# First hand-synchronised five-engine version of the DLRM tower: gathers, two CIN layers over 128 pipelined chunks, and the top MLP

A Trainium2 kernel in raw Bass, reviewed for correctness before it was run.

## The reference

~~~python
import numpy as np
import jax
import jax.numpy as jnp
def _softmax(x, axis=-1):
    return jax.nn.softmax(x, axis=axis)
def _gelu(x):
    return jax.nn.gelu(x, approximate=True)
def _silu(x):
    return jax.nn.silu(x)
def _sigmoid(x):
    return jax.nn.sigmoid(x)
def _layernorm(x, axis=-1, eps=1e-05):
    m = jnp.mean(x, axis=axis, keepdims=True)
    v = jnp.var(x, axis=axis, keepdims=True)
    return (x - m) / jnp.sqrt(v + eps)
def _scatter_add(tgt, idx, src, axis=0):
    return tgt.at[idx].add(src)
def _segment_sum(src, seg, n):
    return jax.ops.segment_sum(src, seg, n)
kernel_name = 'mk_dlrm_tower_d1_rec_r8_3f83d3'
def setup_inputs(seed: int=0):
    np.random.seed(seed)
    _w = jnp.asarray
    def _rec_inputs():
        import jax
        import jax.numpy as jnp
        _tk = jax.random.key(seed)
        dense_ctx = jax.random.normal(jax.random.fold_in(_tk, 190), (1024, 16), jnp.float32)
        ids = jnp.stack([jax.random.randint(jax.random.fold_in(_tk, 200 + f), (1024,), 0, v, jnp.int32) for f, v in enumerate([12500, 125000, 125000, 1250, 1250, 125000, 1000, 1250, 12500, 12500, 12500, 1000, 1250, 1250, 1250, 12500, 1000, 1000, 1250, 1000, 1000, 1000, 1000, 1250, 12500, 1250, 1250, 12500, 1250, 1250, 1000, 1000])], axis=1)
        tbl_0 = 0.05 * jax.random.normal(jax.random.fold_in(_tk, 500 + 0), (12500, 64), jnp.float32)
        tbl_1 = 0.05 * jax.random.normal(jax.random.fold_in(_tk, 500 + 1), (125000, 64), jnp.float32)
        tbl_2 = 0.05 * jax.random.normal(jax.random.fold_in(_tk, 500 + 2), (125000, 64), jnp.float32)
        tbl_3 = 0.05 * jax.random.normal(jax.random.fold_in(_tk, 500 + 3), (1250, 64), jnp.float32)
        tbl_4 = 0.05 * jax.random.normal(jax.random.fold_in(_tk, 500 + 4), (1250, 64), jnp.float32)
        tbl_5 = 0.05 * jax.random.normal(jax.random.fold_in(_tk, 500 + 5), (125000, 64), jnp.float32)
        tbl_6 = 0.05 * jax.random.normal(jax.random.fold_in(_tk, 500 + 6), (1000, 64), jnp.float32)
        tbl_7 = 0.05 * jax.random.normal(jax.random.fold_in(_tk, 500 + 7), (1250, 64), jnp.float32)
        tbl_8 = 0.05 * jax.random.normal(jax.random.fold_in(_tk, 500 + 8), (12500, 64), jnp.float32)
        tbl_9 = 0.05 * jax.random.normal(jax.random.fold_in(_tk, 500 + 9), (12500, 64), jnp.float32)
        tbl_10 = 0.05 * jax.random.normal(jax.random.fold_in(_tk, 500 + 10), (12500, 64), jnp.float32)
        tbl_11 = 0.05 * jax.random.normal(jax.random.fold_in(_tk, 500 + 11), (1000, 64), jnp.float32)
        tbl_12 = 0.05 * jax.random.normal(jax.random.fold_in(_tk, 500 + 12), (1250, 64), jnp.float32)
        tbl_13 = 0.05 * jax.random.normal(jax.random.fold_in(_tk, 500 + 13), (1250, 64), jnp.float32)
        tbl_14 = 0.05 * jax.random.normal(jax.random.fold_in(_tk, 500 + 14), (1250, 64), jnp.float32)
        tbl_15 = 0.05 * jax.random.normal(jax.random.fold_in(_tk, 500 + 15), (12500, 64), jnp.float32)
        tbl_16 = 0.05 * jax.random.normal(jax.random.fold_in(_tk, 500 + 16), (1000, 64), jnp.float32)
        tbl_17 = 0.05 * jax.random.normal(jax.random.fold_in(_tk, 500 + 17), (1000, 64), jnp.float32)
        tbl_18 = 0.05 * jax.random.normal(jax.random.fold_in(_tk, 500 + 18), (1250, 64), jnp.float32)
        tbl_19 = 0.05 * jax.random.normal(jax.random.fold_in(_tk, 500 + 19), (1000, 64), jnp.float32)
        tbl_20 = 0.05 * jax.random.normal(jax.random.fold_in(_tk, 500 + 20), (1000, 64), jnp.float32)
        tbl_21 = 0.05 * jax.random.normal(jax.random.fold_in(_tk, 500 + 21), (1000, 64), jnp.float32)
        tbl_22 = 0.05 * jax.random.normal(jax.random.fold_in(_tk, 500 + 22), (1000, 64), jnp.float32)
        tbl_23 = 0.05 * jax.random.normal(jax.random.fold_in(_tk, 500 + 23), (1250, 64), jnp.float32)
        tbl_24 = 0.05 * jax.random.normal(jax.random.fold_in(_tk, 500 + 24), (12500, 64), jnp.float32)
        tbl_25 = 0.05 * jax.random.normal(jax.random.fold_in(_tk, 500 + 25), (1250, 64), jnp.float32)
        tbl_26 = 0.05 * jax.random.normal(jax.random.fold_in(_tk, 500 + 26), (1250, 64), jnp.float32)
        tbl_27 = 0.05 * jax.random.normal(jax.random.fold_in(_tk, 500 + 27), (12500, 64), jnp.float32)
        tbl_28 = 0.05 * jax.random.normal(jax.random.fold_in(_tk, 500 + 28), (1250, 64), jnp.float32)
        tbl_29 = 0.05 * jax.random.normal(jax.random.fold_in(_tk, 500 + 29), (1250, 64), jnp.float32)
        tbl_30 = 0.05 * jax.random.normal(jax.random.fold_in(_tk, 500 + 30), (1000, 64), jnp.float32)
        tbl_31 = 0.05 * jax.random.normal(jax.random.fold_in(_tk, 500 + 31), (1000, 64), jnp.float32)
        _rk = jax.random.fold_in(_tk, 7)
        W_top1 = 0.0693375 * jax.random.normal(jax.random.fold_in(_tk, 801), (208, 512), jnp.float32)
        W_top2 = 0.0441942 * jax.random.normal(jax.random.fold_in(_tk, 802), (512, 256), jnp.float32)
        W_top3 = 0.0625 * jax.random.normal(jax.random.fold_in(_tk, 803), (256, 1), jnp.float32)
        b_top1 = jnp.zeros((512,), jnp.float32)
        b_top2 = jnp.zeros((256,), jnp.float32)
        return (dense_ctx, ids, tbl_0, tbl_1, tbl_2, tbl_3, tbl_4, tbl_5, tbl_6, tbl_7, tbl_8, tbl_9, tbl_10, tbl_11, tbl_12, tbl_13, tbl_14, tbl_15, tbl_16, tbl_17, tbl_18, tbl_19, tbl_20, tbl_21, tbl_22, tbl_23, tbl_24, tbl_25, tbl_26, tbl_27, tbl_28, tbl_29, tbl_30, tbl_31, W_top1, b_top1, W_top2, b_top2, W_top3)
    dense_ctx, ids, tbl_0, tbl_1, tbl_2, tbl_3, tbl_4, tbl_5, tbl_6, tbl_7, tbl_8, tbl_9, tbl_10, tbl_11, tbl_12, tbl_13, tbl_14, tbl_15, tbl_16, tbl_17, tbl_18, tbl_19, tbl_20, tbl_21, tbl_22, tbl_23, tbl_24, tbl_25, tbl_26, tbl_27, tbl_28, tbl_29, tbl_30, tbl_31, W_top1, b_top1, W_top2, b_top2, W_top3 = _rec_inputs()
    def _L0_rec_setup():
        import jax, jax.numpy as jnp
        import numpy as np
        F0 = 32
        D = 64
        B = 256
        def _cin_layer(h, h0, W, b):
            Hn = h.shape[1]
            Mn = h0.shape[1]
            Wr = W.reshape(W.shape[0], Hn, Mn)
            x = jnp.einsum('bhd,bmd,ohm->bod', h, h0, Wr) + b[None, :, None]
            return jax.nn.relu(x)
        key = jax.random.key(seed)
        k1, k2, k3 = jax.random.split(key, 3)
        inputs = jax.random.normal(k1, (B, F0, D), dtype=jnp.float32)
        W1 = jax.random.normal(k2, (128, F0 * F0), dtype=jnp.float32) * (1.0 / np.sqrt(F0 * F0))
        b1 = jnp.zeros((128,), dtype=jnp.float32)
        W2 = jax.random.normal(k3, (128, 64 * F0), dtype=jnp.float32) * (1.0 / np.sqrt(64 * F0))
        b2 = jnp.zeros((128,), dtype=jnp.float32)
        return {'inputs': inputs, 'W1': W1, 'b1': b1, 'W2': W2, 'b2': b2}
    _L0_rec_all = _L0_rec_setup()
    _L0_rec_in = {k: v for k, v in _L0_rec_all.items() if k in ('W1', 'b1', 'W2', 'b2')}
    del _L0_rec_all
    return {'dense_ctx': dense_ctx, 'ids': ids, 'tbl_0': tbl_0, 'tbl_1': tbl_1, 'tbl_2': tbl_2, 'tbl_3': tbl_3, 'tbl_4': tbl_4, 'tbl_5': tbl_5, 'tbl_6': tbl_6, 'tbl_7': tbl_7, 'tbl_8': tbl_8, 'tbl_9': tbl_9, 'tbl_10': tbl_10, 'tbl_11': tbl_11, 'tbl_12': tbl_12, 'tbl_13': tbl_13, 'tbl_14': tbl_14, 'tbl_15': tbl_15, 'tbl_16': tbl_16, 'tbl_17': tbl_17, 'tbl_18': tbl_18, 'tbl_19': tbl_19, 'tbl_20': tbl_20, 'tbl_21': tbl_21, 'tbl_22': tbl_22, 'tbl_23': tbl_23, 'tbl_24': tbl_24, 'tbl_25': tbl_25, 'tbl_26': tbl_26, 'tbl_27': tbl_27, 'tbl_28': tbl_28, 'tbl_29': tbl_29, 'tbl_30': tbl_30, 'tbl_31': tbl_31, 'W_top1': W_top1, 'b_top1': b_top1, 'W_top2': W_top2, 'b_top2': b_top2, 'W_top3': W_top3, 'L0_rec_W1': _L0_rec_in['W1'], 'L0_rec_b1': _L0_rec_in['b1'], 'L0_rec_W2': _L0_rec_in['W2'], 'L0_rec_b2': _L0_rec_in['b2']}
def reference(dense_ctx, ids, tbl_0, tbl_1, tbl_2, tbl_3, tbl_4, tbl_5, tbl_6, tbl_7, tbl_8, tbl_9, tbl_10, tbl_11, tbl_12, tbl_13, tbl_14, tbl_15, tbl_16, tbl_17, tbl_18, tbl_19, tbl_20, tbl_21, tbl_22, tbl_23, tbl_24, tbl_25, tbl_26, tbl_27, tbl_28, tbl_29, tbl_30, tbl_31, W_top1, b_top1, W_top2, b_top2, W_top3, L0_rec_W1, L0_rec_b1, L0_rec_W2, L0_rec_b2):
    import jax
    import jax.numpy as jnp
    def _L0_rec_ref(inputs, W1, b1, W2, b2):
        import jax, jax.numpy as jnp
        import numpy as np
        F0 = 32
        D = 64
        B = 256
        def _cin_layer(h, h0, W, b):
            Hn = h.shape[1]
            Mn = h0.shape[1]
            Wr = W.reshape(W.shape[0], Hn, Mn)
            x = jnp.einsum('bhd,bmd,ohm->bod', h, h0, Wr) + b[None, :, None]
            return jax.nn.relu(x)
        h0 = inputs
        x1 = _cin_layer(h0, h0, W1, b1)
        next_hidden = x1[:, :64]
        direct1 = x1[:, 64:]
        direct2 = _cin_layer(next_hidden, h0, W2, b2)
        result = jnp.concatenate([direct1, direct2], axis=1)
        return jnp.sum(result, axis=-1)
    e = jnp.stack([tbl_0[ids[:, 0]], tbl_1[ids[:, 1]], tbl_2[ids[:, 2]], tbl_3[ids[:, 3]], tbl_4[ids[:, 4]], tbl_5[ids[:, 5]], tbl_6[ids[:, 6]], tbl_7[ids[:, 7]], tbl_8[ids[:, 8]], tbl_9[ids[:, 9]], tbl_10[ids[:, 10]], tbl_11[ids[:, 11]], tbl_12[ids[:, 12]], tbl_13[ids[:, 13]], tbl_14[ids[:, 14]], tbl_15[ids[:, 15]], tbl_16[ids[:, 16]], tbl_17[ids[:, 17]], tbl_18[ids[:, 18]], tbl_19[ids[:, 19]], tbl_20[ids[:, 20]], tbl_21[ids[:, 21]], tbl_22[ids[:, 22]], tbl_23[ids[:, 23]], tbl_24[ids[:, 24]], tbl_25[ids[:, 25]], tbl_26[ids[:, 26]], tbl_27[ids[:, 27]], tbl_28[ids[:, 28]], tbl_29[ids[:, 29]], tbl_30[ids[:, 30]], tbl_31[ids[:, 31]]], axis=1)
    z = _L0_rec_ref(e, L0_rec_W1, L0_rec_b1, L0_rec_W2, L0_rec_b2)
    z = z.reshape(z.shape[0], -1)
    h = jnp.concatenate([z, dense_ctx], axis=1)
    h = jnp.maximum(h @ W_top1 + b_top1, 0.0)
    h = jnp.maximum(h @ W_top2 + b_top2, 0.0)
    y = h @ W_top3
    return y
_drawn_inputs = setup_inputs
def setup_inputs(seed=0):
    import zlib
    import numpy as np
    out = dict(_drawn_inputs(seed))
    spreads = {'b_top1': (0.0, 2.0),
     'b_top2': (0.0, 2.0),
     'L0_rec_b1': (0.0, 0.318),
     'L0_rec_b2': (0.0, 0.714)}
    factors = {'tbl_0': 8.0,
     'tbl_1': 8.0,
     'tbl_2': 8.0,
     'tbl_3': 8.0,
     'tbl_4': 8.0,
     'tbl_5': 8.0,
     'tbl_6': 8.0,
     'tbl_7': 8.0,
     'tbl_8': 8.0,
     'tbl_9': 8.0,
     'tbl_10': 8.0,
     'tbl_11': 8.0,
     'tbl_12': 8.0,
     'tbl_13': 8.0,
     'tbl_14': 8.0,
     'tbl_15': 8.0,
     'tbl_16': 8.0,
     'tbl_17': 8.0,
     'tbl_18': 8.0,
     'tbl_19': 8.0,
     'tbl_20': 8.0,
     'tbl_21': 8.0,
     'tbl_22': 8.0,
     'tbl_23': 8.0,
     'tbl_24': 8.0,
     'tbl_25': 8.0,
     'tbl_26': 8.0,
     'tbl_27': 8.0,
     'tbl_28': 8.0,
     'tbl_29': 8.0,
     'tbl_30': 8.0,
     'tbl_31': 8.0,
     'L0_rec_W1': 8.0,
     'L0_rec_W2': 8.0,
     'dense_ctx': 8.0}
    for name, (base, spread) in spreads.items():
        noise = np.random.default_rng([zlib.crc32(name.encode()), seed]).standard_normal(out[name].shape)
        drawn = base * np.exp(spread * noise) if base else spread * noise
        out[name] = jnp.asarray(drawn.astype(out[name].dtype))
    for name, factor in factors.items():
        out[name] = (out[name] * factor).astype(out[name].dtype)
    return out
~~~

## The kernel

A first version; none has passed the check yet.

The kernel gathers 32 embedding fields for 1024 rows, then walks 128 chunks of four embedding columns by 128 rows through two CIN layers and sums the results over the embedding dimension. Each chunk is split into three bf16 parts, transposed on the tensor engine and rebuilt as rotated fp32 copies by 0/1 selection matmuls, so that VectorE forms pairwise products lane by lane and TensorE contracts them with weights rearranged on the host. The first layer uses symmetry to halve its products. A ten-slot product ring, double-buffered stacks and accumulators, and absolute semaphore counts keep TensorE, ScalarE and VectorE overlapped, with a three-layer MLP at the end.

~~~python
from contextlib import ExitStack
import concourse.bass as bass
from concourse import mybir
F32 = mybir.dt.float32
BF16 = mybir.dt.bfloat16
I32 = mybir.dt.int32
U32 = mybir.dt.uint32
ALU = mybir.AluOpType
ACT = mybir.ActivationFunctionType
AX_X = mybir.AxisListType.X
P = 128
FIELDS = 32
D = 64
NB = 1024
TILES = NB // P
DD = 4
N = DD * P
PER_TILE = D // DD
CHUNKS = TILES * PER_TILE
HID = 64
CIN = 128
DENSE = 16
TOP1, TOP2 = 512, 256
PARTS = 3
YS, XS = 4, 4
BETA = (31, 30, 16, 13)
B16 = 2
RING = 10
L2G = 4
PER = 3 * L2G + YS + 1 + L2G
MT1, MT2 = TOP1 // P, TOP2 // P
HALF = 512
def first_product(c):
    return c * PER + YS + 1
def dlrm_tower(nc, dense, ids, tables, W_top1, b_top1, W_top2, b_top2, W_top3,
               W1a, W1b, b1, W2, b2, identity, select, out):
    with ExitStack() as ctx:
        def sb(name, shape, dt=F32):
            return ctx.enter_context(nc.sbuf_tensor(name, shape, dt))
        def sem(name):
            return ctx.enter_context(nc.semaphore(name))
        idx = sb("idx", [P, TILES, FIELDS], I32)
        emb = sb("emb", [P, FIELDS, TILES * D])
        ident = sb("ident", [P, P])
        sel32 = sb("sel32", [PARTS * FIELDS, YS + 1, P])
        sel = sb("sel", [PARTS * FIELDS, YS + 1, P], BF16)
        identb = sb("identb", [P, P], BF16)
        w1t = sb("w1t", [P, YS + 1, CIN])
        w2t = sb("w2t", [P, YS * XS, CIN])
        w1s = sb("w1s", [P, YS, CIN])
        bias1 = sb("bias1", [P, 1])
        bias2 = sb("bias2", [P, 1])
        parts = sb("parts", [P, DD, PARTS, FIELDS], BF16)
        rest = sb("rest", [P, DD, FIELDS])
        stack = sb("stack", [PARTS * FIELDS, 2, N], BF16)
        bsb = sb("bsb", [P, 2, N])
        work = sb("work", [P, (RING + 2 * XS) * N])
        prod = work[:, 0:RING * N].rearrange("p (r n) -> p r n", n=N)
        xr = work[:, RING * N:].rearrange("p (c a n) -> p c a n", c=2, a=XS)
        p16 = sb("p16", [P, N])
        d1 = sb("d1", [P, N])
        d2 = sb("d2", [P, N])
        z1 = sb("z1", [P, TILES * N])
        z2 = sb("z2", [P, TILES * N])
        za = sb("za", [P, NB])
        zb = sb("zb", [P, NB])
        wt1 = sb("wt1", [P, 2, TOP1])
        wt2 = sb("wt2", [P, MT1, TOP2])
        wt3 = sb("wt3", [P, MT2])
        bt1 = sb("bt1", [P, MT1])
        bt2 = sb("bt2", [P, MT2])
        ysb = sb("ysb", [1, NB])
        flat = emb[:, :, :].rearrange("p f n -> p (f n)")
        h1 = flat[:, 0:MT1 * NB].rearrange("p (m n) -> p m n", m=MT1)
        h2 = flat[:, MT1 * NB:(MT1 + MT2) * NB].rearrange("p (m n) -> p m n", m=MT2)
        ybank = ctx.enter_context(nc.psum_tensor("ybank", [P, YS + 1, N], F32))
        misc = ctx.enter_context(nc.psum_tensor("misc", [P, N], F32))
        acc2 = ctx.enter_context(nc.psum_tensor("acc2", [P, 2, N], F32))
        misc_b = misc[:, :].bitcast(BF16)
        def ytile(j, parity):
            return ybank[:, YS if j == 0 and parity else j, :]
        s_idx = sem("s_idx")
        s_const = sem("s_const")
        s_w = sem("s_w")
        s_top = sem("s_top")
        s_gath = [sem(f"s_gath{t}") for t in range(TILES)]
        s_rows = sem("s_rows")
        s_zero = sem("s_zero")
        s_cast = sem("s_cast")
        s_w1 = sem("s_w1")
        s_hi = sem("s_hi")
        s_rest = sem("s_rest")
        s_mid = sem("s_mid")
        s_parts = sem("s_parts")
        s_tp = sem("s_tp")
        s_stack = sem("s_stack")
        s_bgen = sem("s_bgen")
        s_b = sem("s_b")
        s_y = sem("s_y")
        s_prod = sem("s_prod")
        s_used = sem("s_used")
        s_x = sem("s_x")
        s_shuf = sem("s_shuf")
        s_d1 = sem("s_d1")
        s_d2 = sem("s_d2")
        s_z1 = sem("s_z1")
        s_z2 = sem("s_z2")
        s_zf = sem("s_zf")
        s_mm = sem("s_mm")
        s_act = sem("s_act")
        s_out = sem("s_out")
        block = ctx.enter_context(nc.Block())
        @block.sync
        def _(sp):
            sp.dma_start(idx[:, :, :], ids.rearrange("(t p) f -> p t f", p=P)).then_inc(s_idx, 16)
            sp.dma_start(ident[:, :], identity).then_inc(s_const, 16)
            sp.dma_start(sel32[:, :, :], select.rearrange("p (j n) -> p j n", n=P)).then_inc(s_const, 16)
            sp.dma_start(w1t[:, :, :], W1a.rearrange("p (t o) -> p t o", o=CIN)).then_inc(s_w, 16)
            sp.dma_start(w1s[:, :, :], W1b.rearrange("p (t o) -> p t o", o=CIN)).then_inc(s_w, 16)
            sp.dma_start(w2t[:, :, :], W2.rearrange("p (t o) -> p t o", o=CIN)).then_inc(s_w, 16)
            sp.dma_start(bias1[:, :], b1).then_inc(s_w, 16)
            sp.dma_start(bias2[:, :], b2).then_inc(s_w, 16)
            sp.wait_ge(s_zero, 3)
            z_rows = HID + CIN
            sp.dma_start(wt1[HID:P, 0, :], W_top1[0:HID, :]).then_inc(s_top, 16)
            sp.dma_start(wt1[:, 1, :], W_top1[HID:z_rows, :]).then_inc(s_top, 16)
            sp.dma_start(wt1[0:DENSE, 0, :], W_top1[z_rows:z_rows + DENSE, :]).then_inc(s_top, 16)
            sp.dma_start(wt2[:, :, :], W_top2.rearrange("(k p) n -> p k n", p=P)).then_inc(s_top, 16)
            sp.dma_start(wt3[:, :], W_top3).then_inc(s_top, 16)
            sp.dma_start(bt1[:, :], b_top1).then_inc(s_top, 16)
            sp.dma_start(bt2[:, :], b_top2).then_inc(s_top, 16)
            sp.dma_start(za[0:DENSE, :], dense).then_inc(s_top, 16)
            for t in range(TILES):
                sp.wait_ge(s_gath[t], 16 * FIELDS)
                sp.sem_inc(s_rows, PER_TILE)
            sp.wait_ge(s_act, 2 * (MT1 + MT2 + 1))
            sp.dma_start(out.rearrange("b o -> o b"), ysb[0:1, :]).then_inc(s_out, 16)
            sp.wait_ge(s_out, 16)
        @block.gpsimd
        def _(pool):
            pool.wait_ge(s_idx, 16)
            for t in range(TILES):
                for f in range(FIELDS):
                    nc.gpsimd.indirect_dma_start(
                        emb[:, f, t * D:(t + 1) * D], None, tables[f],
                        bass.IndirectOffsetOnAxis(idx[:, t, f:f + 1].bitcast(U32), 0)).then_inc(s_gath[t], 16)
        def transpose_parts(pe, c):
            pe.wait_ge(s_parts, c + 1)
            for dd in range(DD):
                last = nc.tensor.transpose(misc_b[0:PARTS * FIELDS, dd * P:(dd + 1) * P],
                                           parts[:, dd, :, :].rearrange("p k f -> p (k f)"), identb[:, :])
            last.then_inc(s_tp, 1)
        def make_y(j, parity):
            nc.tensor.matmul(ytile(j, parity), sel[:, j, :], stack[:, parity, :],
                             start=True, stop=True).then_inc(s_y, 1)
        def make_b(pe, c, parity):
            pe.wait_ge(s_stack, c + 1)
            nc.tensor.matmul(misc[:, :], sel[:, YS, :], stack[:, parity, :],
                             start=True, stop=True).then_inc(s_bgen, 1)
        def layer1(pe, c, before):
            pe.wait_ge(s_b, c + 1)
            for j in range(YS):
                pe.wait_ge(s_prod, before + j + 1)
                nc.tensor.matmul(misc[:, :], w1t[:, j, :], prod[:, (12 + j) % RING, :],
                                 start=(j == 0), stop=False).then_inc(s_used, 1)
            pe.wait_ge(s_prod, before + YS + 1)
            nc.tensor.matmul(misc[:, :], w1t[:, YS, :], p16[:, :], start=False, stop=True).then_inc(s_used, 1)
        def layer2_group(pe, c, parity, j, slot, before, start, stop):
            for a in range(XS):
                pe.wait_ge(s_prod, before + a + 1)
                nc.tensor.matmul(acc2[:, parity, :], w2t[:, j * XS + a, :], prod[:, (slot + a) % RING, :],
                                 start=(start and a == 0), stop=(stop and a == XS - 1)).then_inc(s_used, 1)
        @block.tensor
        def _(pe):
            pe.wait_ge(s_const, 32)
            pe.wait_ge(s_w, 16 * 5)
            pe.wait_ge(s_w1, 2)
            pe.wait_ge(s_cast, 2)
            transpose_parts(pe, 0)
            make_b(pe, 0, 0)
            for j in range(YS):
                make_y(j, 0)
            layer1(pe, 0, 0)
            pe.wait_ge(s_x, 2)
            pe.wait_ge(s_d1, 1)
            transpose_parts(pe, 1)
            def iteration(c, parity, last1=False, last2=False, start2=True):
                at = first_product(c)
                if start2:
                    pe.wait_ge(s_d2, c - 1)
                layer2_group(pe, c, parity, 1, 0, at, True, False)
                if not last1:
                    make_b(pe, c + 1, 1 - parity)
                    make_y(0, 1 - parity)
                    pe.wait_ge(s_prod, at + L2G)
                    make_y(1, 1 - parity)
                layer2_group(pe, c, parity, 2, L2G, at + L2G, False, False)
                if not last1:
                    pe.wait_ge(s_prod, at + 2 * L2G)
                    make_y(2, 1 - parity)
                layer2_group(pe, c, parity, 3, 2 * L2G, at + 2 * L2G, False, False)
                if not last1:
                    pe.wait_ge(s_prod, at + 3 * L2G)
                    make_y(3, 1 - parity)
                    layer1(pe, c + 1, at + 3 * L2G)
                skip = 0 if last1 else YS + 1
                layer2_group(pe, c, parity, 0, 3 * L2G + YS, at + 3 * L2G + skip, False, True)
                if not last2:
                    pe.wait_ge(s_x, 2 * c + 4)
                    pe.wait_ge(s_d1, c + 2)
                    transpose_parts(pe, c + 2)
            iteration(0, 0, start2=False)
            iteration(1, 1, start2=False)
            with pe.Fori(2, CHUNKS - 3, 2) as c:
                iteration(c, 0)
                iteration(c + 1, 1)
            iteration(CHUNKS - 2, 0, last2=True)
            iteration(CHUNKS - 1, 1, last1=True, last2=True)
            pe.wait_ge(s_top, 16 * 8)
            n = 0
            for half in range(NB // HALF):
                cols = slice(half * HALF, (half + 1) * HALF)
                pe.wait_ge(s_zf, 2 * (half + 1))
                for m in range(MT1):
                    if n >= YS:
                        pe.wait_ge(s_act, n - YS + 1)
                    for k, z in enumerate((za, zb)):
                        last = nc.tensor.matmul(ybank[:, n % YS, :], wt1[:, k, m * P:(m + 1) * P], z[:, cols],
                                                start=(k == 0), stop=(k == 1))
                    last.then_inc(s_mm, 1)
                    n += 1
                for m in range(MT2):
                    pe.wait_ge(s_act, n)
                    for k in range(MT1):
                        last = nc.tensor.matmul(ybank[:, n % YS, :], wt2[:, k, m * P:(m + 1) * P],
                                                h1[:, k, cols], start=(k == 0), stop=(k == MT1 - 1))
                    last.then_inc(s_mm, 1)
                    n += 1
                pe.wait_ge(s_act, n)
                for k in range(MT2):
                    last = nc.tensor.matmul(ybank[0:1, n % YS, :], wt3[:, k:k + 1], h2[:, k, cols],
                                            start=(k == 0), stop=(k == MT2 - 1))
                last.then_inc(s_mm, 1)
                n += 1
        def chunk_rows(c):
            return emb[:, :, bass.ds(c * DD, DD)].rearrange("p f d -> p d f")
        def split_high(act, c):
            act.wait_ge(s_rows, c + 1)
            act.wait_ge(s_tp, c)
            nc.scalar.copy(parts[:, :, 0, :], chunk_rows(c)).then_inc(s_hi, 1)
        def split_middle(act, c):
            act.wait_ge(s_rest, c + 1)
            nc.scalar.copy(parts[:, :, 1, :], rest[:, :, :]).then_inc(s_mid, 1)
        def copy_stack(act, c, parity):
            act.wait_ge(s_tp, c + 1)
            nc.scalar.copy(stack[:, parity, :], misc_b[0:PARTS * FIELDS, 0:N]).then_inc(s_stack, 1)
        def copy_b(act, c, parity):
            act.wait_ge(s_bgen, c + 1)
            nc.scalar.copy(bsb[:, parity, :], misc[:, :]).then_inc(s_b, 1)
        def relu1(act, c, parity, before, first=False):
            act.wait_ge(s_used, before + YS + 1)
            for half in range(2):
                nc.scalar.activation(xr[half * HID:(half + 1) * HID, parity, 0, :], misc[0:HID, :], ACT.Relu,
                                     bias=bias1[0:HID, :]).then_inc(s_x, 1)
            if not first:
                act.wait_ge(s_z1, c)
            nc.scalar.activation(d1[HID:P, :], misc[HID:P, :], ACT.Relu, bias=bias1[HID:P, :]).then_inc(s_d1, 1)
        @block.scalar
        def _(act):
            act.wait_ge(s_const, 32)
            nc.scalar.copy(identb[:, :], ident[:, :]).then_inc(s_cast, 1)
            nc.scalar.copy(sel[:, :, :], sel32[:, :, :]).then_inc(s_cast, 1)
            act.wait_ge(s_w, 16 * 5)
            act.wait_ge(s_rows, 1)
            nc.scalar.copy(parts[:, :, 0, :], emb[:, :, 0:DD].rearrange("p f d -> p d f")).then_inc(s_hi, 1)
            split_middle(act, 0)
            copy_stack(act, 0, 0)
            copy_b(act, 0, 0)
            split_high(act, 1)
            split_middle(act, 1)
            relu1(act, 0, 0, 0, first=True)
            def iteration(c, parity, last1=False, last2=False, first=False):
                at = first_product(c)
                if not last1:
                    copy_stack(act, c + 1, 1 - parity)
                if not last2:
                    split_high(act, c + 2)
                if not last1:
                    copy_b(act, c + 1, 1 - parity)
                if not last2:
                    split_middle(act, c + 2)
                if not last1:
                    relu1(act, c + 1, 1 - parity, at + 3 * L2G)
                act.wait_ge(s_used, at + (PER - YS - 1 if last1 else PER))
                if not first:
                    act.wait_ge(s_z2, c)
                nc.scalar.activation(d2[:, :], acc2[:, parity, :], ACT.Relu, bias=bias2[:, :]).then_inc(s_d2, 1)
            iteration(0, 0, first=True)
            iteration(1, 1)
            with act.Fori(2, CHUNKS - 3, 2) as c:
                iteration(c, 0)
                iteration(c + 1, 1)
            iteration(CHUNKS - 2, 0, last2=True)
            iteration(CHUNKS - 1, 1, last1=True, last2=True)
            act.wait_ge(s_top, 16 * 8)
            n = 0
            for half in range(NB // HALF):
                cols = slice(half * HALF, (half + 1) * HALF)
                for m in range(MT1):
                    act.wait_ge(s_mm, n + 1)
                    nc.scalar.activation(h1[:, m, cols], ybank[:, n % YS, :], ACT.Relu,
                                         bias=bt1[:, m:m + 1]).then_inc(s_act, 1)
                    n += 1
                for m in range(MT2):
                    act.wait_ge(s_mm, n + 1)
                    nc.scalar.activation(h2[:, m, cols], ybank[:, n % YS, :], ACT.Relu,
                                         bias=bt2[:, m:m + 1]).then_inc(s_act, 1)
                    n += 1
                act.wait_ge(s_mm, n + 1)
                nc.scalar.copy(ysb[0:1, cols], ybank[0:1, n % YS, :]).then_inc(s_act, 1)
                n += 1
        def split_rest(dve, c):
            dve.wait_ge(s_hi, c + 1)
            nc.vector.tensor_tensor(rest[:, :, :], chunk_rows(c), parts[:, :, 0, :], ALU.subtract)\
              .then_inc(s_rest, 1)
        def split_low(dve, c):
            dve.wait_ge(s_mid, c + 1)
            nc.vector.tensor_tensor(parts[:, :, 2, :], rest[:, :, :], parts[:, :, 1, :], ALU.subtract)\
              .then_inc(s_parts, 1)
        def products1(dve, c, parity, before, first=False):
            dve.wait_ge(s_b, c + 1)
            for j in range(YS):
                dve.wait_ge(s_y, YS * c + j + 1)
                if not first:
                    dve.wait_ge(s_used, before + j + 1 - RING)
                nc.vector.tensor_tensor(prod[:, (12 + j) % RING, :], ytile(j, parity), bsb[:, parity, :],
                                        ALU.mult).then_inc(s_prod, 1)
            rows = slice(B16 * FIELDS, (B16 + 1) * FIELDS)
            if not first:
                dve.wait_ge(s_used, before + YS + 1 - PER)
            nc.vector.tensor_tensor(p16[0:FIELDS, :], ytile(0, parity)[0:FIELDS, :], bsb[rows, parity, :],
                                    ALU.mult).then_inc(s_prod, 1)
        def products2(dve, c, parity, j, slot, before, back, shuffles=False):
            for a in range(XS):
                if shuffles and a:
                    nc.vector.stream_shuffle(xr[:, parity, a, :], xr[:, parity, 0, :],
                                             [(i + a) % FIELDS for i in range(FIELDS)]).then_inc(s_shuf, 1)
                    dve.wait_ge(s_shuf, c * (XS - 1) + a)
                if back:
                    dve.wait_ge(s_used, before + a + 1 - back)
                nc.vector.tensor_tensor(prod[:, (slot + a) % RING, :], ytile(j, parity), xr[:, parity, a, :],
                                        ALU.mult).then_inc(s_prod, 1)
        def add_z(dve, c, z, d, lo, ready, done):
            dve.wait_ge(ready, c + 1)
            if not isinstance(c, int) or c > 0:
                dve.wait_ge(done, c)
            here = z[lo:P, bass.ds(c // PER_TILE * N, N)]
            nc.vector.tensor_tensor(here, here, d[lo:P, :], ALU.add).then_inc(done, 1)
        @block.vector
        def _(dve):
            nc.vector.memset(p16[:, :], 0.0).then_inc(s_zero, 1)
            nc.vector.memset(za[:, :], 0.0).then_inc(s_zero, 1)
            nc.vector.memset(wt1[:, 0, :], 0.0).then_inc(s_zero, 1)
            nc.vector.memset(z1[:, :], 0.0).then_inc(s_zero, 1)
            nc.vector.memset(z2[:, :], 0.0).then_inc(s_zero, 1)
            dve.wait_ge(s_w, 16 * 5)
            nc.vector.tensor_tensor(w1t[:, 1:YS, :], w1t[:, 1:YS, :], w1s[:, 1:YS, :], ALU.add).then_inc(s_w1, 1)
            nc.vector.tensor_tensor(w1t[:, 0, :], w1t[:, 0, :], w1s[:, 0, :], ALU.add).then_inc(s_w1, 1)
            split_rest(dve, 0)
            split_low(dve, 0)
            dve.wait_ge(s_zero, 5)
            products1(dve, 0, 0, 0, first=True)
            split_rest(dve, 1)
            split_low(dve, 1)
            def iteration(c, parity, last1=False, last2=False, first=False):
                at = first_product(c)
                dve.wait_ge(s_x, 2 * c + 2)
                dve.wait_ge(s_y, YS * c + YS)
                products2(dve, c, parity, 1, 0, at, 0 if first else RING + 1, shuffles=True)
                if not last2:
                    split_rest(dve, c + 2)
                products2(dve, c, parity, 2, L2G, at + L2G, 0 if first else RING)
                if not last2:
                    split_low(dve, c + 2)
                products2(dve, c, parity, 3, 2 * L2G, at + 2 * L2G, RING)
                add_z(dve, c, z1, d1, HID, s_d1, s_z1)
                if not first:
                    add_z(dve, c - 1, z2, d2, 0, s_d2, s_z2)
                if not last1:
                    products1(dve, c + 1, 1 - parity, at + 3 * L2G)
                skip = 0 if last1 else YS + 1
                products2(dve, c, parity, 0, 3 * L2G + YS, at + 3 * L2G + skip, RING + 1 - (YS + 1 - skip))
            iteration(0, 0, first=True)
            iteration(1, 1)
            with dve.Fori(2, CHUNKS - 3, 2) as c:
                iteration(c, 0)
                iteration(c + 1, 1)
            iteration(CHUNKS - 2, 0, last2=True)
            iteration(CHUNKS - 1, 1, last1=True, last2=True)
            add_z(dve, CHUNKS - 1, z2, d2, 0, s_d2, s_z2)
            dve.wait_ge(s_z1, CHUNKS)
            dve.wait_ge(s_z2, CHUNKS)
            for half in range(NB // HALF):
                cols = slice(half * HALF, (half + 1) * HALF)
                wide = slice(half * HALF * DD, (half + 1) * HALF * DD)
                for z, zs, lo in ((z1, za, HID), (z2, zb, 0)):
                    nc.vector.tensor_reduce(zs[lo:P, cols].rearrange("p (t b) -> p t b", b=P),
                                            z[lo:P, wide].rearrange("p (t d b) -> p t b d", d=DD, b=P),
                                            AX_X, ALU.add).then_inc(s_zf, 1)
def kernel(**inputs):
    import numpy as np
    import concourse.bacc as bacc
    from concourse.bass_utils import run_bass_kernel_spmd
    select = np.zeros((PARTS * FIELDS, YS + 1, 4, FIELDS), np.float32)
    for j in range(YS + 1):
        for q in range(4):
            turn = BETA[q] if j == YS else 4 * j + 16 * (q // 2)
            for i in range(FIELDS):
                select[(i + turn) % FIELDS::FIELDS, j, q, i] = 1.0
    def pair_rows(q, i, j, a):
        y = (i + 4 * j + 16 * (q // 2)) % FIELDS
        return (32 * (q % 2) + (i + a) % FIELDS, y)
    q, i = (v.reshape(-1) for v in np.meshgrid(np.arange(4), np.arange(FIELDS), indexing="ij"))
    w1 = np.asarray(inputs["L0_rec_W1"]).reshape(CIN, FIELDS, FIELDS)
    w2 = np.asarray(inputs["L0_rec_W2"]).reshape(CIN, HID, FIELDS)
    w1a = np.zeros((P, YS + 1, CIN), w1.dtype)
    w1b = np.zeros((P, YS, CIN), w1.dtype)
    for j in range(YS):
        y, b = (i + 4 * j + 16 * (q // 2)) % FIELDS, (i + np.array(BETA)[q]) % FIELDS
        w1a[:, j], w1b[:, j] = w1[:, y, b].T, w1[:, b, y].T
    w1b[B16 * FIELDS:(B16 + 1) * FIELDS, 0] = 0
    first = np.arange(FIELDS)
    w1a[0:FIELDS, YS] = w1[:, first, (first + 16) % FIELDS].T
    w2p = np.stack([w2[(slice(None), *pair_rows(q, i, j, a))].T for j in range(YS) for a in range(XS)], axis=1)
    arrays = {f"tbl_{f}": np.ascontiguousarray(inputs[f"tbl_{f}"]) for f in range(FIELDS)}
    for name in ("ids", "W_top1", "W_top2"):
        arrays[name] = np.ascontiguousarray(inputs[name])
    arrays["dense"] = np.ascontiguousarray(np.asarray(inputs["dense_ctx"]).T)
    for name, parts in (("b_top1", MT1), ("b_top2", MT2), ("W_top3", MT2), ("L0_rec_b1", 1), ("L0_rec_b2", 1)):
        arrays[name] = np.ascontiguousarray(np.asarray(inputs[name]).reshape(parts, P).T)
    arrays["W1a"], arrays["W1b"], arrays["W2"] = w1a.reshape(P, -1), w1b.reshape(P, -1), w2p.reshape(P, -1)
    arrays["identity"] = np.eye(P, dtype=np.float32)
    arrays["select"] = select.reshape(PARTS * FIELDS, (YS + 1) * P)
    nc = bacc.Bacc("TRN2", target_bir_lowering=False, num_devices=1)
    aps = {name: nc.dram_tensor(f"in_{name}", a.shape, mybir.dt.from_np(a.dtype), kind="ExternalInput").ap()
           for name, a in arrays.items()}
    out = nc.dram_tensor("out", (NB, 1), F32, kind="ExternalOutput").ap()
    dlrm_tower(nc, aps["dense"], aps["ids"], [aps[f"tbl_{f}"] for f in range(FIELDS)],
               aps["W_top1"], aps["b_top1"], aps["W_top2"], aps["b_top2"], aps["W_top3"],
               aps["W1a"], aps["W1b"], aps["L0_rec_b1"], aps["W2"], aps["L0_rec_b2"],
               aps["identity"], aps["select"], out)
    r = run_bass_kernel_spmd(nc, [{f"in_{name}": a for name, a in arrays.items()}], core_ids=[0])
    return r.results[0]["out"]
~~~

## The check

The check is the build for the chip, then a run in the instruction-level simulator with its race detector on. The run must end, and the outputs must be finite and agree with the reference within bounds. The ways it can end:

A. it passes
B. a data race: two accesses to the same memory (SBUF, PSUM or DRAM) that nothing orders, a PSUM bank conflict among them
C. a semaphore race: a wait that different increments can meet, or an increment or clear that is not ordered with a wait and can change what the wait sees
D. deadlock or hang: instructions wait on each other for ever, whether the build finds the cycle, the simulator stops, or the run times out
E. NaN or inf turns up in an output or on the way
F. wrong values: finite, but they differ from the reference by more than the check allows
G. a read of memory that was never written or still holds another tile's data, or an access out of bounds
H. the build refuses the kernel: no space, an operand or instruction that the hardware rules do not allow, or a check of the builder such as low-precision accumulation
I. the chip stops the program with an error

## The review, before the run

**Product ring (most arithmetic).** VectorE makes 21 products per trip in the order j1, j2, j3, the next chunk's five, then j0. TensorE consumes them in the same order, and `first_product(c) = 21c + 5` matches on both sides. Twenty products use ring slots, which is exactly two turns. Required against coded `s_used`, with `at` the trip start:
- j1: the previous owner of the slot gives at+a-10. The code has `RING + 1`, also at+a-10.
- j2: needs at-6, at-5, at-3, at-2. The code gives at+a-5, equal or stricter.
- j3: needs at+a-1, equal.
- Layer-1 products: need at+j+3, equal.
- p16: needs at-4, equal to `before + YS + 1 - PER`.
- j0: needs at+a+7. `back` is 11 normally and 6 with `last1`; both give that value.
- Trip 0 skips waits although slots 2–5 hold chunk 0's layer-1 products. `wait_ge(s_x, 2)` covers it, because `relu1` waited for `s_used >= 5`.

**PSUM.** 5 + 1 + 2 banks fill all eight.
- `misc` cycles transpose, `copy_stack`, `make_b`, `copy_b`, `layer1`, `relu1`. The edges are `s_tp`, `s_stack`, `s_bgen`, `s_b`, `s_used`, then `s_x >= 2c+4` and `s_d1 >= c+2`. No link is missing.
- `make_y(1..3)` overwrite banks only after `s_prod` reaches at+4, at+8, at+12, the last readers. Y0 alternates banks 0 and 4; its old reader is behind the previous trip's j0 group.
- `acc2`: `s_d2 >= c-1` covers chunk c-2 in the same bank.
- MLP: `s_act >= n-3` frees bank n%4.
- The four bf16 transposes sharing a bank each overwrite disjoint columns and accumulate nothing.

**SBUF reuse.**
- `parts`: `split_high` waits `s_tp`; the middle and low writes follow through `s_rest` and `s_mid`.
- `rest`: the ScalarE reader precedes the next `s_hi`, and VectorE's own reader is behind `s_parts`, then `s_tp`.
- `stack`, `bsb` and `xr` of the same parity were last used two chunks earlier, behind `s_tp`, `s_bgen` and `s_used`.
- `d1` and `d2` are guarded by `s_z1` and `s_z2`.
- `h1`/`h2` overlay `emb` only after `s_zf`, when all splits are over.
- VectorE read-after-write is explicit: `s_shuf` after each shuffle, `done` in `add_z`, `s_zero >= 5`. The Trainium skill's VectorE perf-modes page says program order alone does not make this safe.

**Semaphores.** Shared DMA semaphores are waited on only at full totals: 32, 80, 128, and 512 per gather tile. The rest each have one incrementing engine. `s_rows` reaches 128, as chunk 127 needs. `s_act` ends at 14.

**Deadlock.** In trip c, ScalarE's `copy_b` needs `make_b`, which needs j1's products and `copy_stack`. `split_low` needs `split_middle` behind that. `products1` needs Y0..Y3, whose waits are on earlier products. `relu1` needs `add_z(c)`, which VectorE issues before those products. There is no cycle. `last1`/`last2` drop matching work on all three engines, and the loop covers c = 2..124 with an exclusive or inclusive end.

**Mathematics.** Offsets (31,30,16,13) against 4j and 4j+16 give differences 0 and 17–31. Difference 16 comes from `p16`, and the diagonal's `w1b` is zeroed. Layer 2 covers 4j+16h-a, all 32 residues for both hidden halves. The 64/128/16 rows of `W_top1` land beside the matching `za`/`zb` rows; gaps are zeroed before the DMAs (`s_zero >= 3`). Three bf16 parts nearly recover fp32.

**Space, legality and initialisation.** About 188 KB per partition is used, under roughly 208 KiB. `p16` mixes start partitions 0 and 64, but one input is PSUM, so the SBUF-pair restriction does not apply. Every tensor_tensor has at most one PSUM input. `p16[32:128]` is zeroed, all 96 stack rows are written, and `zb` is fully written.

**Least trust:** builder handling of the register loops. There are dozens of distinct `wait_ge` expressions per body, `c // PER_TILE * N` inside `bass.ds`, and a range 2..125 that step 2 does not divide. The largest offset, (124+1+2)*4+4 = 512, just fits. Shuffle direction is the second doubt.

Chances: A 0.71, B 0.05, C 0.02, D 0.03, E 0.01, F 0.04, G 0.02, H 0.11, I 0.01.
Forecast: A.

## The result

The version passed the check.

## Why

The version passed. No earlier try and no run with a part left out is shown, so the reasons below come from reading the code. Every "would have broken" is not run.

**Product ring.** VectorE makes and TensorE consumes 21 products per chunk trip, 16 in the last, in one order. Twenty of them use the ten ring slots, which is two full turns, so each slot position repeats every trip. The thresholds are exact for j1, for j3, for layer 1, for j0 and for j2's last two products. For j2's first two they are one stricter. The delicate one is j0's `RING + 1 - (YS + 1 - skip)`. It gives 11 normally and 6 when the next chunk's five products are absent, and both resolve to at+a+7. A constant 11 in the last trip would have given at+a+2. VectorE could then have overwritten a slot that TensorE had yet to read.

**Trip 0.** The j1 and j2 waits are switched off, although slots 2 to 5 hold chunk 0's layer-1 products. `dve.wait_ge(s_x, 2 * c + 2)` covers them, because `relu1` first did `act.wait_ge(s_used, before + YS + 1)`. The same wait covers `p16` in trip 0, where its coded count comes to 1 and chunk 0's `p16` is consumed at 5.

**The `misc` bank.** It carries transposes, the B matmul and layer 1 in turn. The last edge is `pe.wait_ge(s_d1, c + 2)`. Keeping only `s_x` would have let the next transposes, on partitions 0 to 95, meet ScalarE's read of partitions 64 to 127.

**Y banks.** `make_y(1)`, `make_y(2)` and `make_y(3)` each overwrite a bank after its last reader. The explicit `s_prod` waits in front of them repeat what the preceding `layer2_group` already waited for on the same engine. Dropping them alone would change nothing. Moving a `make_y` ahead of its group without its wait would race. Y0 has a second bank because j0 is the last group of the trip.

**Accumulators.** `acc2` alternates by parity, and `pe.wait_ge(s_d2, c - 1)` covers chunk c-2. `d1` and `d2` have one buffer each, freed by `act.wait_ge(s_z1, c)` and `act.wait_ge(s_z2, c)`. `add_z` also waits on its own `done`, so successive read-modify-writes of one `z` slice are ordered.

**Splitting.** `split_high` waits for the earlier transposes. `s_tp` in turn implies `s_parts` and `s_mid`, so `parts` and `rest` are both free when they are rewritten.

**Gathers.** Each row tile has its own semaphore, waited on only at `16 * FIELDS`. SyncE then adds 16 to `s_rows`, so chunk c's wait for c+1 means that tile c // 16 has landed.

**Arithmetic.** The four offsets against the four j's give 16 rotation differences, 0 and 17 to 31. The half turn, difference 16, comes from `p16`, and the reversed weights in `w1b` are zeroed on the diagonal. Layer 2's 4j+16h-a takes all 32 residues. Had that row block of `w1b` stayed nonzero, the diagonal terms would have counted twice.

**Loops.** `Fori(2, CHUNKS - 3, 2)` runs bodies at 2 to 124, each covering two chunks. Chunks 0, 1, 126 and 127 are peeled, and 127 + 1 groups of four columns fill `emb` to exactly 512.

The pass shows that the builder accepts the register expressions and that the shuffle direction matches the weights. It does not show the size of the numerical error, nor which waits are redundant.

## On a chip

A simulator pass does not show what a run on a chip would do, and no such run is shown. The Trainium skill's PSUM page says that two engines touching one bank and quadrant at once raise an error and can give wrong data, so the `misc`, Y-bank and `acc2` edges counted from the code must hold under real timing too.

## The review in hindsight

The forecast was right. The deciding step was the product-ring table, which set the required `s_used` beside the coded value for each group, including `back` being "11 normally and 6 with `last1`" and the waits skipped in trip 0. The chain of edges around `misc` closed another dangerous place. The review's line for `p16` holds from trip 1 on; it did not count trip 0 separately, where the wait on `s_x` already covers it.

Two parts were thinner than the rest. Numerics got one sentence, "Three bf16 parts nearly recover fp32", with no magnitudes worked out, although tables and CIN weights are scaled by 8. The indirect gathers, with their `U32` view of the ids, and the transposed store of `out` were not discussed as operands. Neither cost anything here.

The least-trusted place, register expressions in the loops, was a fair doubt that reading the kernel alone could not settle.

## What to carry to other kernels

When a ring is shared by groups of different kinds, compute for every group the count at which the slot's previous owner is consumed, and set it beside the coded wait, with peeled trips counted separately. For a PSUM bank that serves several purposes in turn, follow each hand-over to its last reader, including readers of only some partitions. Where waits are skipped in a first trip, find the other wait that covers them; here it was the one on `s_x`.
